# A change to a kernel

A Trainium2 kernel in raw Bass. Each change is traced through the code before it is run; then its result is given, and at the end why.

## The kernel

This version passes the check below. Parts that the changes do not touch are left out, as marked.

~~~python
from contextlib import ExitStack
import concourse.bass as bass
from concourse import mybir
F32 = mybir.dt.float32
BF16 = mybir.dt.bfloat16
F16 = mybir.dt.float16
U32 = mybir.dt.uint32
ALU = mybir.AluOpType
ACT = mybir.ActivationFunctionType
AX = mybir.AxisListType
ds = bass.ds
P = 128
BATCH, SEQ, D = 4, 256, 128
TOK = BATCH * SEQ
TILES = TOK // P
BANK = 512
EPS = 1e-5
class Tally:
    def __init__(self, engine, sem, before=0):
        self.engine, self.sem, self.n, self.before = engine, sem, 0, before
# ... lines 21 to 31 left out
    def sb(self, name, shape, dt=F32):
        return self.ctx.enter_context(self.nc.sbuf_tensor(name, shape, dt))
    def sem(self, name):
        self.sems.append(self.nc.alloc_semaphore(name=f"{self.tag}_{name}"))
        return self.sems[-1]
class Weights:
# ... lines 38 to 40 left out
    def sb(self, name, shape):
        return self.ctx.enter_context(self.nc.sbuf_tensor(name, shape, F32))
    def load(self, sp):
        for dst, src in self.pairs:
            sp.dma_start(dst, src).then_inc(self.loaded, 16)
# ... lines 46 to 51 left out
class Shared:
    def __init__(self, nc, ctx):
# ... lines 54 to 56 left out
        self.ct = r.sb("ctx_cols", [P, TOK])
        self.ident, self.ones_row = r.sb("identity", [P, P]), r.sb("ones_row", [1, P])
        self.psum = ctx.enter_context(nc.psum_tensor("banks", [P, 8, BANK], F32))
# ... lines 60 to 106 left out
def selective_scan(nc, g, a):
    with ExitStack() as ctx:
# ... lines 109 to 119 left out
        parts = r.sb("row_parts", [96, 1, TOK], BF16)
# ... lines 121 to 141 left out
        const_done, xt_psum, xt_ready, ct_psum, ct_ready = (r.sem(n) for n in (
# ... lines 143 to 158 left out
        cols = lambda h: slice(h * BANK, (h + 1) * BANK)
# ... lines 160 to 162 left out
        def _(sp):
            sp.dma_start(g.x[:], a["x"].rearrange("b (h p) c -> p (b h) c", p=P)).then_inc(loaded["x"], 16)
            sp.dma_start(w_in[:], a["L0_attn_w_in"]).then_inc(loaded["w"], 16)
            sp.dma_start(w_x[:], a["L0_attn_w_x"]).then_inc(loaded["w"], 16)
            sp.dma_start(w_dt[:], a["L0_attn_w_dt"]).then_inc(loaded["w"], 16)
            sp.dma_start(ctx_rows[:], a["ctx_1024"].rearrange("b (h p) c -> p (b h) c", p=P)).then_inc(loaded["ctx"], 16)
            g.memory.load(sp)
            sp.wait_ge(c_taken, 1)
            sp.dma_start(c_memory, c_rows[:]).then_inc(c_stored, 16)
            sp.wait_ge(c_stored, 16)
            sp.wait_ge(dt_ready, 2)
            for n in range(STATES):
                if n >= 4:
                    sp.wait_ge(hc_ready, n - 3)
                sp.dma_start(c_wide[n % 4][:], c_memory[n:n + 1, :].broadcast_to([P, TOK])).then_inc(c_wide_ready[n % 4], 16)
            g.expert.load(sp)
        @block.gpsimd
        def _(pool):
# ... lines 181 to 194 left out
            nc.gpsimd.memset(parts[:], 0.0).then_inc(const_done, 1)
# ... lines 196 to 201 left out
            nc.gpsimd.tensor_tensor(inp_left[:], inp[:], parts[0:STATES, 0, :], ALU.subtract).then_inc(inp_left_ready, 1)
# ... lines 203 to 213 left out
        def _(act):
# ... lines 215 to 219 left out
            act.wait_ge(xt_psum, 1)
            nc.scalar.copy(g.xt[:, 0:BANK], bank[0]).then_inc(xt_ready, 1)
            for h in range(2):
                act.wait_ge(u_psum, h + 1)
                nc.scalar.copy(u[:, cols(h)], bank[2 + h]).then_inc(u_ready, 1)
            for h in range(2):
                act.wait_ge(low_psum, h + 1)
                nc.scalar.copy(low[:, cols(h)], bank[4 + h][0:DT_RANK, :]).then_inc(low_ready, 1)
            steps = Tally(act, act_steps)
            for h in range(2):
                act.wait_ge(z_psum, h + 1)
                nc.scalar.activation(absz[:, cols(h)], bank[6 + h], ACT.Abs, bias=vecs[:, 0:1]).then_inc(soft_begun, 1)
# ... lines 232 to 234 left out
            for h in range(2):
                act.wait_ge(act_steps, h + 1)
                nc.scalar.activation(soft[:, cols(h)], absz[:, cols(h)], ACT.Ln, bias=1.0).then_inc(soft_ready, 1)
# ... lines 238 to 252 left out
            nc.scalar.copy(parts[32:32 + STATES, 0, :], inp_mid[:]).then_inc(inp_parts, 1)
            decays(2)
            act.wait_ge(inp_last_ready, 1)
            nc.scalar.copy(parts[64:64 + STATES, 0, :], inp_left[:]).then_inc(inp_parts_last, 1)
# ... lines 257 to 264 left out
            nc.scalar.copy(y[:, cols(1)], sums[1]).then_inc(y_left, 1)
# ... lines 266 to 269 left out
        def _(pe):
# ... lines 271 to 274 left out
            for h in range(2):
                pe.wait_ge(xt_ready, 2)
                nc.tensor.matmul(bank[2 + h], w_in[:], g.xt[:, cols(h)], start=True, stop=True).then_inc(u_psum, 1)
# ... lines 278 to 281 left out
            for h in range(2):
                pe.wait_ge(low_ready, h + 1)
                nc.tensor.matmul(bank[6 + h], w_dt[:], low[:, cols(h)], start=True, stop=True).then_inc(z_psum, 1)
# ... lines 285 to 350 left out
        def _(dve):
            steps = Tally(dve, dve_steps)
            dve.wait_ge(xt_psum, 2)
            nc.vector.tensor_copy(g.xt[:, BANK:], bank[1]).then_inc(xt_ready, 1)
# ... lines 355 to 372 left out
            for h in range(2):
                dve.wait_ge(dt_ready, h + 1)
                nc.vector.tensor_tensor(dtu[:, cols(h)], dt[:, cols(h)], u[:, cols(h)], ALU.mult).then_inc(dtu_ready, 1)
            dve.wait_ge(ct_psum, 2)
            for h in range(2):
                nc.vector.tensor_copy(g.ct[:, cols(h)], bank[6 + h]).then_inc(ct_ready, 1)
# ... lines 379 to 385 left out
            nc.vector.tensor_copy(parts[0:STATES, 0, :], inp[:]).then_inc(inp_rounded, 1)
# ... lines 387 to 394 left out
            for n in range(STATES):
                scan(n)
                if n == 1:
                    dve.wait_ge(inp_rounded, 2)
                    nc.vector.tensor_tensor(inp_left[:], inp_left[:], inp_mid[:], ALU.subtract).then_inc(inp_last_ready, 1)
            dve.wait_ge(half_summed, 1)
            nc.vector.tensor_copy(y[:, cols(0)], sums[0]).then_inc(y_cast, 1)
# ... lines 402 to 415 left out
PAIRS = HEADS // 2
# ... lines 417 to 421 left out
class MemoryWeights(Weights):
    def __init__(self, nc, ctx, a):
# ... lines 424 to 426 left out
        self.bqk = self.sb("bq_bk_cols", [P, 2, PAIRS])
# ... lines 428 to 436 left out
        half = lambda name, shape: ctx.enter_context(nc.sbuf_tensor(name, shape, F16))
# ... lines 438 to 444 left out
        self.const_done, self.mk_psum, self.mk_hi_ready = (nc.alloc_semaphore(name=f"xattn_{n}") for n in (
# ... lines 446 to 469 left out
def memory_attention(nc, g, a):
    with ExitStack() as ctx:
        r = Resources(nc, ctx, g.sems, "xattn")
        given = g.memory
        w, w_hi, wo, bo, bv, mk, mv, bqk = given.w, given.w_hi, given.wo, given.bo, given.bv, given.mk, given.mv, given.bqk
# ... lines 475 to 495 left out
        xt_psum, x_hi_ready, x_lo_ready, mk_lo_ready, x_biased = (r.sem(n) for n in (
            "xt_psum", "x_hi_ready", "x_lo_ready", "mk_lo_ready", "x_biased"))
        wqk_lo_ready, ct_lo_ready = given.wqk_lo_ready, given.ct_lo_ready
        bv_lo_ready, mv_hi_ready, mv_lo_ready, v_ones = (r.sem(n) for n in (
# ... lines 500 to 532 left out
        def wait_free(engine, what):
            s = place[what]
            if s >= 2:
                kind, i = ring[s - 2]
                engine.wait_ge(freed[kind][0], freed[kind][1](i))
        @block.sync
        def _(sp):
            sp.wait_ge(g.graph.zeroed, 3)
# ... lines 541 to 543 left out
        def _(pool):
            nc.gpsimd.memset(v_hi[:, :, :, DK], 1.0).then_inc(v_ones, 1)
            nc.gpsimd.memset(v_lo[:, :, :, DK], 0.0).then_inc(v_ones, 1)
# ... lines 547 to 555 left out
            for n in range(UN):
# ... lines 557 to 562 left out
                if n == 8:
                    pool.wait_ge(xt_psum, 2)
                    add_bias(nc, g.x, bo).then_inc(x_biased, 1)
        @block.tensor
        def _(pe):
            for t in range(TILES):
                ins = nc.tensor.transpose(banks_of(("x", 0))[:, t // 4, (t % 4) * P:(t % 4 + 1) * P], g.x[:, t, :], g.ident[:])
                if t % 4 == 3:
                    ins.then_inc(xt_psum, 1)
# ... lines 572 to 647 left out
            def values(n):
# ... lines 649 to 654 left out
                if n == 0:
                    pe.wait_ge(mv_lo_ready, 1)
                    pe.wait_ge(v_ones, 2)
# ... lines 658 to 691 left out
            for n in range(UN + 2):
# ... lines 693 to 696 left out
                if n < UN:
                    scores(n)
                    for kind, i in extras.get(n, []):
                        extra[kind](i)
# ... lines 701 to 710 left out
        def _(act):
            for j in range(2):
                act.wait_ge(xt_psum, j + 1)
                nc.scalar.copy(x_hi[:, j * BANK:(j + 1) * BANK], banks_of(("x", 0))[:, j, :]).then_inc(x_hi_ready, 1)
            def split_projections(p):
# ... lines 716 to 718 left out
                for j in range(2):
                    nc.scalar.activation(qk_hi[p % 4][:, j, :], qk_bank[:, j * SEQ:(j + 1) * SEQ], ACT.Identity,
                                         bias=bqk[:, j, p % PAIRS:p % PAIRS + 1]).then_inc(qk_hi_ready, 1)
# ... lines 722 to 746 left out
            for n in range(UN):
                exps(n)
                for kind, i in extras.get(n, []):
                    extra[kind](i)
# ... lines 751 to 759 left out
        def _(dve):
            steps = Tally(dve, steps_done)
            for j in range(2):
                dve.wait_ge(x_hi_ready, j + 1)
                nc.vector.tensor_tensor(x_lo[:, j * BANK:(j + 1) * BANK], banks_of(("x", 0))[:, j, :],
                                        x_hi[:, j * BANK:(j + 1) * BANK], ALU.subtract).then_inc(x_lo_ready, 1)
                if j == 0:
                    low = slice(DK, P)
                    nc.vector.tensor_tensor(bv_parts[low, :], bv[low, :], bv_parts[low, :], ALU.subtract)\
                        .then_inc(bv_lo_ready, 1)
            def projections_low(p):
                dve.wait_ge(qk_hi_ready, 2 * p + 2)
                for j in range(2):
                    nc.vector.scalar_tensor_tensor(qk_lo[p % 4][:, j, :], qk_bank[:, j * SEQ:(j + 1) * SEQ],
                                                   bqk[:, j, p % PAIRS:p % PAIRS + 1], qk_hi[p % 4][:, j, :],
                                                   ALU.add, ALU.subtract).then_inc(qk_lo_ready, 1)
# ... lines 776 to 781 left out
            def copy_maxima(n):
# ... lines 783 to 785 left out
                nc.vector.tensor_copy(max_row[n % 2][:], row_banks[:, 0, KEYS:BANK]).then_inc(max_row_ready, 1)
# ... lines 787 to 801 left out
            def values_low(t):
                dve.wait_ge(v_hi_ready, t + 1)
                nc.vector.tensor_tensor(v_lo[:, t, :, 0:DK].rearrange("p (f h) d -> p f h d", f=2),
                                        banks_of(("v", t)).rearrange("p f (h d) -> p f h d", d=DK),
                                        v_hi[:, t, :, 0:DK].rearrange("p (f h) d -> p f h d", f=2), ALU.subtract)\
                    .then_inc(v_lo_ready, 1)
            def residual(t):
                dve.wait_ge(y_psum, t + 1)
                if t == 0:
                    dve.wait_ge(x_biased, 1)
# ... lines 812 to 817 left out
            nc.vector.tensor_tensor(mk_lo[:].rearrange("p (f c) m -> p f (c m)", f=2), banks_of(("mk", 0)),
                                    mk_hi[:].rearrange("p (f c) m -> p f (c m)", f=2), ALU.subtract).then_inc(mk_lo_ready, 1)
# ... lines 820 to 824 left out
            for n in range(UN + 3):
# ... lines 826 to 831 left out
                if n >= 1:
                    for kind, i in extras.get(n - 1, []):
                        extra[kind](i)
# ... lines 835 to 845 left out
def add_bias(nc, x, bias):
    return nc.gpsimd.tensor_tensor(x[:], x[:], bias[:].unsqueeze(1).broadcast_to([P, TILES, D]), ALU.add)
# ... lines 848 to 867 left out
def expert_block(nc, g, a):
    with ExitStack() as ctx:
# ... lines 870 to 903 left out
        x_biased, const_done, xt_psum, xt_ready, qkv_psum, qkv_ready = (r.sem(n) for n in (
            "x_biased", "const_done", "xt_psum", "xt_ready", "qkv_psum", "qkv_ready"))
# ... lines 906 to 930 left out
        def _(sp):
            def load_expert(e, k):
                sp.dma_start(w1[k][:], a["L0_ffn_w1"].rearrange("c e h -> c (e h)")[:, ds(e * D, D)])\
# ... lines 934 to 936 left out
            with sp.Fori(1, EXPERTS // 2) as i:
                for k in range(2):
                    sp.wait_ge(he_psum, 2 * i + k - 1)
                    load_expert(2 * i + k, k)
        @block.gpsimd
        def _(pool):
# ... lines 943 to 949 left out
            pool.wait_ge(xt_psum, 2)
            nc.gpsimd.tensor_tensor(x_out[:], g.x[:], b_out[:].unsqueeze(1).broadcast_to([P, TILES, D]), ALU.add)\
                .then_inc(x_biased, 1)
            pool.wait_ge(x_biased, 1)
            nc.gpsimd.tensor_tensor(g.x[:], g.x[:], gain[:, 3, :].unsqueeze(1).broadcast_to([P, TILES, D]), ALU.add)\
                .then_inc(x_biased, 1)
# ... lines 956 to 966 left out
        def _(pe):
            transpose_rows(nc, pe, g.x, None, g.ident[:], bank[6:8], xt_psum)
# ... lines 969 to 990 left out
            def hidden(i, k, first):
# ... lines 992 to 995 left out
                for j in range(2):
                    ins = nc.tensor.matmul(bank[2 * k + j], w1[k][:], ht[:, j * BANK:(j + 1) * BANK],
# ... lines 998 to 1010 left out
            def spread_mask(e, first):
                if not first:
                    pe.wait_ge(hem_ready, e)
                for j in range(2):
                    ins = nc.tensor.matmul(bank[4 + j], pick_flat[:, ds(e * P, P)],
                                           maskt_b[:, j * BANK:(j + 1) * BANK], start=True, stop=True)
# ... lines 1017 to 1036 left out
        def _(act):
            act.wait_ge(xt_psum, 1)
            nc.scalar.copy(g.xt[:, 0:BANK], bank[6]).then_inc(xt_ready, 1)
# ... lines 1040 to 1046 left out
            nc.scalar.copy(ht[:, 0:BANK], bank[4]).then_inc(ht_ready, 1)
            act.wait_ge(lsub_ready, 1)
            nc.scalar.activation(logit[:], logit[:], ACT.Exp).then_inc(lexp_ready, 1)
            def gelus(e, k, first):
# ... lines 1051 to 1053 left out
                nc.scalar.activation(halves(he[k][:]), pair[k], ACT.Gelu, bias=b1[:, ds(e, 1)]).then_inc(he_ready, 1)
# ... lines 1055 to 1062 left out
        def _(dve):
            steps = Tally(dve, dve_steps)
            dve.wait_ge(xt_psum, 2)
            nc.vector.tensor_copy(g.xt[:, BANK:], bank[7]).then_inc(xt_ready, 1)
# ... lines 1067 to 1082 left out
            nc.vector.tensor_tensor(sc_rows, sc_rows, bc(peak), ALU.subtract).then_inc(sub_ready, 1)
# ... lines 1084 to 1098 left out
            dve.wait_ge(x_biased, 2)
# ... lines 1100 to 1108 left out
            nc.vector.tensor_copy(ht[:, BANK:], bank[5]).then_inc(ht_ready, 1)
# ... lines 1110 to 1115 left out
            nc.vector.tensor_tensor(logit[:], logit[:], bce(lmax), ALU.subtract).then_inc(lsub_ready, 1)
# ... lines 1117 to 1155 left out
GHEADS, GK = 16, 64
GPAIRS = GHEADS // 2
# ... lines 1158 to 1160 left out
class GraphWeights(Weights):
# ... lines 1162 to 1180 left out
    def zero(self):
        for z in (self.lin_t, *self.w_g):
            self.nc.gpsimd.memset(z[:], 0.0).then_inc(self.zeroed, 1)
def graph_attention(nc, g, a):
    with ExitStack() as ctx:
# ... lines 1186 to 1191 left out
        HALF = GHEADS // 2
# ... lines 1193 to 1195 left out
        ones = r.sb("g_ones", [P, P], F16)
        b_parts = r.sb("g_bias_parts", [P, 2, 2, GK], F16)
        b_low = r.sb("g_bias_low", [P, 2, GK])
        bias = [r.sb(f"g_bias_rows{l}", [P, HALF, GK], F16) for l in range(2)]
# ... lines 1200 to 1204 left out
        x_hi, x_lo = r.sb("xn_cols_hi", [P, TOK], F16), r.sb("xn_cols_lo", [P, TOK], F16)
        wqk_hi, wqk_lo = r.sb("g_wqk_hi", [P, 2, GHEADS * GK], F16), r.sb("g_wqk_lo", [P, 2, GHEADS * GK], F16)
        wv_hi, wv_lo = r.sb("g_wv_hi", [P, GHEADS * GK], F16), r.sb("g_wv_lo", [P, GHEADS * GK], F16)
        qk_hi = [r.sb(f"gqk_hi{i}", [P, 2, SEQ], F16) for i in range(2)]
        qk_lo = [r.sb(f"gqk_lo{i}", [P, 2, SEQ], F16) for i in range(2)]
        e = [r.sb(f"g_probs{i}", [P, 2, CK]) for i in range(2)]
        prod = [r.sb(f"g_diag_products{i}", [P, 2, 2, P]) for i in range(2)]
        et_hi = r.sb("g_probs_cols_hi", [P, GU, 2, CK], F16)
        et_lo = r.sb("g_probs_cols_lo", [P, GU, 2, CK], F16)
        v_hi = r.sb("g_values_hi", [P, GT, GHEADS, GW], F16)
        v_lo = r.sb("g_values_lo", [P, GT, GHEADS, GW], F16)
# ... lines 1216 to 1219 left out
        cols = [z.rearrange("p (c n) -> p c n", c=GPAIRS) for z in (
# ... lines 1221 to 1230 left out
        xh_ready, xt_psum, x_hi_ready, x_lo_ready, w_hi_ready, w_lo_ready, wq_lo_ready = (r.sem(n) for n in (
            "xh_ready", "xt_psum", "x_hi_ready", "x_lo_ready", "w_hi_ready", "w_lo_ready", "wq_lo_ready"))
        v_ones, v_psum, v_hi_ready, v_ready, v_lo_ready, diff_ready = (r.sem(n) for n in (
            "v_ones", "v_psum", "v_hi_ready", "v_ready", "v_lo_ready", "diff_ready"))
# ... lines 1235 to 1263 left out
        def _(pool):
# ... lines 1265 to 1267 left out
            steps.add(nc.gpsimd.memset(bias[0][:], 0.0))
            steps.add(nc.gpsimd.memset(bias[1][:], 0.0))
# ... lines 1270 to 1274 left out
            nc.gpsimd.tensor_tensor(wqk_lo[:, 1, :], w_qk[:, 1, :], wqk_hi[:, 1, :], ALU.subtract)\
                .then_inc(w_lo_ready, 1)
            pool.wait_ge(w_hi_ready, 3)
            nc.gpsimd.tensor_tensor(wv_lo[:], wv[:], wv_hi[:], ALU.subtract).then_inc(w_lo_ready, 1)
            nc.gpsimd.memset(v_hi[:, :, :, GK], 1.0).then_inc(v_ones, 1)
            nc.gpsimd.memset(v_lo[:, :, :, GK], 0.0).then_inc(v_ones, 1)
# ... lines 1281 to 1287 left out
            steps.step(nc.gpsimd.tensor_tensor(b_parts[:, :, 1, :], b_g[:], b_parts[:, :, 0, :], ALU.subtract))
            for l in range(2):
                for i in range(4):
                    row = slice(32 * i, 32 * i + 1)
                    nc.gpsimd.tensor_copy(bias[l][row], b_parts[row, l, i % 2, :].unsqueeze(1)
                                          .broadcast_to([1, HALF, GK])).then_inc(bias_ready, 1)
            pool.wait_ge(bias_ready, 8)
            def values_low(ch, n):
# ... lines 1296 to 1298 left out
                nc.gpsimd.tensor_tensor(v_lo[:, t, some, 0:GK], v[:, t, some, :], v_hi[:, t, some, 0:GK],
                                        ALU.subtract).then_inc(v_lo_ready, 1)
# ... lines 1301 to 1307 left out
            def normalise(n):
# ... lines 1309 to 1315 left out
                nc.gpsimd.tensor_tensor(m[:, 2 * b:2 * b + 2, some, :], on[:, 2 * b:2 * b + 2, some, :],
                                        v[:, 2 * b:2 * b + 2, some, :], ALU.subtract).then_inc(diff_ready, 1)
# ... lines 1318 to 1331 left out
        def _(pe):
# ... lines 1333 to 1349 left out
            def value_rows(ch, n):
                t, half = v_group(n)
                at, some = token(ch, t), slice(half * BANK, (half + 1) * BANK)
# ... lines 1353 to 1432 left out
            def graph_product(ch, k, l, i):
# ... lines 1434 to 1436 left out
                for h in range(2):
                    part = slice(h * GK, (h + 1) * GK)
                    nc.tensor.matmul(bank[4 + (i + h) % 3], ones[part, :], bias[l][part].rearrange("p h d -> p (h d)"),
                                     start=True, stop=False, skip_group_check=True)
                for c in range(GPAIRS):
                    for h in range(2):
                        part = slice(h * GK, (h + 1) * GK)
                        ins = nc.tensor.matmul(bank[4 + (i + h) % 3][:, c * GK:(c + 1) * GK], cols[k % 4][part, c, :],
# ... lines 1445 to 1453 left out
            def out_product(ch, k, t, by, first, last):
# ... lines 1455 to 1457 left out
                for c in range(GPAIRS):
                    ins = nc.tensor.matmul(bank[7][:, at:at + D], cols[k % 4][:, c, :], by[:, c, :],
# ... lines 1460 to 1552 left out
            transpose_rows(nc, pe, xh, None, g.ident[:], bank[4:6], xt_psum)
# ... lines 1554 to 1562 left out
            pe.wait_ge(v_ones, 2)
# ... lines 1564 to 1567 left out
        def _(act):
# ... lines 1569 to 1576 left out
            for j in range(2):
                act.wait_ge(xt_psum, j + 1)
                nc.scalar.activation(x_hi[:, j * BANK:(j + 1) * BANK], bank[4 + j], ACT.Copy, scale=gamma_in[:, 0:1])\
# ... lines 1580 to 1587 left out
            def exps(n):
# ... lines 1589 to 1592 left out
                for h in range(2):
                    for s, lo, hi in ((0, 0, 2 * P), (1, 2 * P, CK)):
                        ins = nc.scalar.activation(e[n % 2][:, h, lo:hi], bank[2 * (n % 2) + h][:, lo:hi], ACT.Exp,
                                                   bias=negmax[n % 2][:, s, h:h + 1])
# ... lines 1597 to 1606 left out
            def copy_cols(ch, k):
# ... lines 1608 to 1612 left out
                nc.scalar.copy(halves(cols[k % 4].rearrange("p c n -> p (c n)")), two_banks[k % 2])\
# ... lines 1614 to 1673 left out
        def _(dve):
# ... lines 1675 to 1681 left out
            nc.vector.scalar_tensor_tensor(wqk_lo[:, 0, :], w_qk[:, 0, :], GK ** -0.5, wqk_hi[:, 0, :], ALU.mult,
                                           ALU.subtract).then_inc(wq_lo_ready, 1)
            for j in range(2):
                some = slice(j * BANK, (j + 1) * BANK)
                dve.wait_ge(x_hi_ready, j + 1)
                nc.vector.scalar_tensor_tensor(x_lo[:, some], bank[4 + j], gamma_in[:, 0:1], x_hi[:, some], ALU.mult,
                                               ALU.subtract).then_inc(x_lo_ready, 1)
            def projections_low(n):
                dve.wait_ge(qk_hi_ready, n + 1)
                nc.vector.tensor_tensor(qk_lo[n % 2][:].rearrange("p j n -> p (j n)"), qk_bank(n),
                                        qk_hi[n % 2][:].rearrange("p j n -> p (j n)"), ALU.subtract)\
# ... lines 1693 to 1705 left out
            def split_low(n):
                dve.wait_ge(et_hi_ready, n + 1)
                nc.vector.tensor_tensor(et_lo[:, n % GU], two_banks[2][:, :, 0:CK], et_hi[:, n % GU], ALU.subtract)\
# ... lines 1709 to 1743 left out
            def feats_low(ch, t):
                dve.wait_ge(feat_ready, 3 * GT * ch + 2 * t + 2)
                nc.vector.tensor_tensor(f1_lo[:, t, :, 0:GK], f1[:, t], f1_hi[:, t, :, 0:GK], ALU.subtract)\
# ... lines 1747 to 1832 left out
NHEADS, NK = 16, 8
NW = NK + 1
class NarrowWeights(Weights):
    def __init__(self, nc, ctx, a):
        super().__init__(nc, ctx, "narrow")
        self.w, self.bqk = self.sb("n_w", [P, 4, D]), self.sb("n_bqk", [P, 2])
        self.bv, self.bo = self.sb("n_bv", [P, D]), self.sb("n_bo", [P, D])
        self.pairs = [(self.w[:, j, :], a[f"L1_xattn_W{name}"]) for j, name in enumerate("qkvo")] + [
            (self.bqk[:, 0:1], a["L1_xattn_bq"]), (self.bqk[:, 1:2], a["L1_xattn_bk"]),
            (self.bv[:], every_row(a["L1_xattn_bv"])), (self.bo[:], every_row(a["L1_xattn_bo"])),
        ]
def narrow_attention(nc, g, a):
    with ExitStack() as ctx:
        r = Resources(nc, ctx, g.sems, "narrow")
        given = g.narrow
        w, bqk, bv, bo = given.w, given.bqk, given.bv, given.bo
# ... lines 1849 to 1855 stand in the diff
        v_heads = v[:, 0:TILES * NHEADS * NW].rearrange("p (t h w) -> p t h w", t=TILES, w=NW)
# ... lines 1857 to 1862 stand in the diff
        on = r.sb("n_out", [P, TILES, D])
# ... lines 1864 to 1870 stand in the diff
        parts_ready = [r.sem(f"{name}_parts_ready") for name in "qk"]
        parts_saved = [[r.sem(f"{name}_parts_saved{half}") for half in range(2)] for name in "qk"]
        terms_ready = [r.sem(f"terms_ready{half}") for half in range(2)]
        rows_done, max_ready, diag_ready, scored, exp_ready, pv_done = (r.sem(n) for n in (
            "rows_done", "max_ready", "diag_ready", "scored", "exp_ready", "pv_done"))
        oc_ready, oc_turned, rsum_ready, on_ready, on_turned, ont_ready = (r.sem(n) for n in (
            "oc_ready", "oc_turned", "rsum_ready", "on_ready", "on_turned", "ont_ready"))
        y_psum, y_ready, dve_steps = (r.sem(n) for n in ("y_psum", "y_ready", "dve_steps"))
        bank = [g.psum[:, i, :] for i in range(8)]
        rows_pair, q_pair, k_pair, v_pair = (g.psum[:, i:i + 2, :] for i in (0, 2, 4, 6))
        score_pair = [q_pair, k_pair]
        o_bank, turn_bank = bank[6], bank[7]
        place = lambda n: (n // 2 // GROUPS, n // 2 % GROUPS, n % 2)
        half_of = lambda b: b // 2
        tokens = lambda b: slice(b % 2 * SEQ, b % 2 * SEQ + SEQ)
        head_rows = lambda hp, h: slice(32 * (2 * hp + h), 32 * (2 * hp + h) + TERMS)
        turn_after = {2 * GROUPS * b + 2 * GROUPS + 3: b for b in range(BATCH)}
        output_after = {2 * GROUPS * b + 2 * GROUPS + 5: b for b in range(BATCH)}
# ... lines 1889 to 1896 left out
                ring.append(("out", output_after[n]))
        freed = {"quad": (on_ready, lambda i: i + 1), "turn": (ont_ready, lambda i: i + 1),
                 "out": (y_ready, lambda i: QT * (i + 1))}
        block = ctx.enter_context(nc.Block())
        def wait_free(engine, what):
            at = ring.index(what)
            if at >= 1:
                kind, i = ring[at - 1]
# ... lines 1905 to 1926 stand in the diff
            nc.gpsimd.tensor_copy(ident_h[:], g.ident[:]).then_inc(consts_ready, 1)
            given.wait(pool)
            pool.wait_ge(xt_psum, 2)
            add_bias(nc, g.x, bo).then_inc(x_biased, 1)
            pool.wait_ge(consts_ready, 2)
            def spread_maxima(n):
                pool.wait_ge(max_ready, n + 1)
                if n >= 3:
# ... lines 1935 to 1937 left out
                                        max_col[n % 2][:].rearrange("p h q -> p (h q)").unsqueeze(2)
                                        .broadcast_to([P, 2 * QT, P]), ALU.mult).then_inc(diag_ready, 1)
            for n in range(STEPS):
                spread_maxima(n)
        @block.tensor
        def _(pe):
            transpose_rows(nc, pe, g.x, None, g.ident[:], bank[0:2], xt_psum)
# ... lines 1945 to 1953 stand in the diff
            ins.then_inc(v_psum, 1)
            def row_scores(n):
                b, c, hp = place(n)
# ... lines 1957 to 1963 stand in the diff
                        part = head_rows(hp, h)
                        ins = nc.tensor.matmul(rows_pair[:, h, qt * SEQ:(qt + 1) * SEQ],
                                               queries[part, c, at.start + qt * P:at.start + (qt + 1) * P],
                                               keys[part, c, at], start=True, stop=True)
                ins.then_inc(rows_done, 1)
            def scores(n):
                b, c, hp = place(n)
                if n == 0:
                    pe.wait_ge(parts_ready[0], 2)
                if n == 1:
                    pe.wait_ge(parts_ready[1], 2)
# ... lines 1975 to 1977 left out
                queries, keys = op[0][half_of(b)], op[1][half_of(b)]
# ... lines 1979 to 1991 left out
            def values(u):
                b, c = u // GROUPS, u % GROUPS
                pe.wait_ge(exp_ready, 2 * u + 2)
                if u == 0:
                    pe.wait_ge(v_ready, 2)
                    pe.wait_ge(v_ones, 2)
                else:
                    pe.wait_ge(oc_ready, u)
                for kt in range(2):
                    for j in range(GH):
                        head = ((2 * b + kt) * NHEADS + GH * c + j) * NW
# ... lines 2003 to 2013 left out
            def turn_out(b):
                wait_free(pe, ("turn", b))
                pe.wait_ge(on_ready, GROUPS * (b + 1))
# ... lines 2017 to 2037 left out
                if n in turn_after:
                    turn_out(turn_after[n])
                if n in output_after:
                    output(output_after[n])
        @block.scalar
        def _(act):
            act.wait_ge(xt_psum, 1)
# ... lines 2045 to 2056 stand in the diff
                    act.wait_ge(pv_done, (n - 4) // 2 + 1)
                nc.scalar.activation(e[n % 4][:].rearrange("p h k n -> p h (k n)"), score_pair[n % 2], ACT.Exp,
                                     scale=NK ** -0.5).then_inc(exp_ready, 1)
            def copy_quad(u):
                act.wait_ge(pv_done, u + 1)
                if u >= 2:
                    act.wait_ge(oc_turned, u - 1)
                nc.scalar.copy(oc[u % 2][:], o_bank[:, 0:SEQ]).then_inc(oc_ready, 1)
            for n in range(2 * QUADS + 3):
                if n < STEPS:
                    exps(n)
                if n % 2 == 1 and n >= 3:
                    copy_quad((n - 3) // 2)
            norm_finish(nc, act, nb, 1, rsd, g.x)
        @block.vector
        def _(dve):
            steps = Tally(dve, dve_steps)
            dve.wait_ge(xt_psum, 2)
# ... lines 2075 to 2086 stand in the diff
                                        v_pair[:, half, :].rearrange("p (t h d) -> p t h d", t=4, d=NK),
                                        bv[:].rearrange("p (h d) -> p h d", d=NK).unsqueeze(1)
                                        .broadcast_to([P, 4, NHEADS, NK]), ALU.add).then_inc(v_ready, 1)
            def maxima(n):
                dve.wait_ge(rows_done, n + 1)
                if n >= 2:
                    dve.wait_ge(diag_ready, n - 1)
                nc.vector.tensor_reduce(max_col[n % 2][:], rows_pair.rearrange("p h (q n) -> p h q n", q=QT), AX.X, ALU.max,
                                        negate=True).then_inc(max_ready, 1)
            def normalise(u):
                b, c = u // GROUPS, u % GROUPS
                dve.wait_ge(oc_turned, u + 1)
                o = turn_bank[:, 0:QT * P].rearrange("p (q j w) -> p q j w", q=QT, j=GH)
                nc.vector.reciprocal(rsum[u % 2][:], o[:, :, :, NK]).then_inc(rsum_ready, 1)
                dve.wait_ge(rsum_ready, u + 1)
                nc.vector.tensor_tensor(on[:, QT * b:QT * b + QT, c * 32:(c + 1) * 32].rearrange("p q (j d) -> p q j d", j=GH),
                                        o[:, :, :, 0:NK], rsum[u % 2][:].unsqueeze(3).broadcast_to([P, QT, GH, NK]),
# ... lines 2104 to 2108 left out
            def residual(b):
                dve.wait_ge(y_psum, b + 1)
                if b == 0:
                    dve.wait_ge(x_biased, 1)
# ... lines 2113 to 2149 left out
def quantised_ffn(nc, g, a):
    with ExitStack() as ctx:
# ... lines 2152 to 2178 left out
        xt_psum, xt_ready, h_psum, mid_ready, conv_ready, silu_ready = (r.sem(n) for n in (
            "xt_psum", "xt_ready", "h_psum", "mid_ready", "conv_ready", "silu_ready"))
# ... lines 2181 to 2195 left out
        def _(pe):
# ... lines 2197 to 2200 left out
            transpose_rows(nc, pe, xq, None, g.ident[:], bank[4:6], xt_psum)
            pe.wait_ge(w_ready, 1)
            pe.wait_ge(xt_ready, 2)
            for c in range(CHUNKS):
                if c >= 2:
                    pe.wait_ge(conv_ready, c - 1)
                for j in range(2):
                    ins = nc.tensor.matmul(bank[2 * (c % 2) + j], w1[:, c * P:(c + 1) * P],
                                           xqt[:, j * BANK:(j + 1) * BANK], start=True, stop=True)
# ... lines 2210 to 2236 left out
        def _(act):
            act.wait_ge(xt_psum, 1)
            nc.scalar.copy(xqt[:, 0:BANK], bank[4]).then_inc(xt_ready, 1)
            given.wait(act)
            for c in range(CHUNKS):
# ... lines 2242 to 2244 left out
                nc.scalar.activation(halves(conv[c % 2][:]), pair[c % 2], ACT.Identity, scale=taps[:, c, 1:2],
                                     bias=cb[:, c:c + 1]).then_inc(mid_ready, 1)
# ... lines 2247 to 2258 left out
        def _(dve):
# ... lines 2260 to 2264 left out
            def quant_scales(top, scale, back, cols):
                steps.step(nc.vector.tensor_scalar(top[:, cols], top[:, cols], LEAST, None, ALU.max))
                steps.step(nc.vector.reciprocal(scale[:, cols], top[:, cols]))
                steps.step(nc.vector.tensor_scalar(scale[:, cols], scale[:, cols], 127.0, None, ALU.mult))
                steps.step(nc.vector.reciprocal(back[:, cols], scale[:, cols]))
# ... lines 2270 to 2276 left out
            for t in range(TILES):
                ins = nc.vector.tensor_scalar(xq[:, t, :], xq[:, t, :], MAGIC, back[:, t:t + 1],
                                              ALU.subtract, ALU.mult)
# ... lines 2280 to 2284 left out
            for j, w in enumerate((w1, w2)):
                steps.step(nc.vector.tensor_scalar(w[:], w[:], wscale[:, j:j + 1], MAGIC, ALU.mult, ALU.add))
                steps.step(nc.vector.tensor_scalar(w[:], w[:], MAGIC, 1.0, ALU.subtract, ALU.min))
            steps.add(nc.vector.tensor_scalar(w2b[:], w2[:], -1.0, None, ALU.max))
            nc.vector.tensor_scalar(w1[:], w1[:], -1.0, wback[:, 0:1], ALU.max, ALU.mult).then_inc(w_ready, 1)
            dve.wait_ge(xt_psum, 2)
            nc.vector.tensor_copy(xqt[:, BANK:], bank[5]).then_inc(xt_ready, 1)
# ... lines 2292 to 2300 left out
            for grp in range(2):
                cols = slice(4 * grp, 4 * grp + 4)
                dve.wait_ge(g_psum, grp + 1)
                steps.step(nc.vector.tensor_reduce(top2[:, cols], g.psum[:, 4 * grp:4 * grp + 4, :], AX.X, ALU.max,
                                                   apply_absolute_value=True))
                quant_scales(top2, scale2, back2, cols)
# ... lines 2307 to 2311 left out
                nc.vector.tensor_scalar(hq[:, cols, :], big[:, cols, :], MAGIC, None, ALU.subtract)\
# ... lines 2313 to 2322 left out
def store(nc, g, out):
    stored = nc.alloc_semaphore(name="stored")
    with nc.Block() as block:
        @block.sync
        def _(sp):
            sp.dma_start(out.rearrange("b (h p) c -> p (b h) c", p=P), g.x[:]).then_inc(stored, 16)
            sp.wait_ge(stored, 16)
# ... lines 2330 to 2352 left out
def kernel(**inputs):
# ... lines 2354 to 2373 left out
    for name in given:
        a = _np.ascontiguousarray(given[name])
        arrays[f"in_{name}_dram"] = a
        args[name] = nc.dram_tensor(f"in_{name}_dram", a.shape, _mybir.dt.from_np(a.dtype), kind="ExternalInput").ap()
    shape, dtype = _OUTS[0]
    out = nc.dram_tensor("out_0_dram", shape, _mybir.dt.from_np(_np.dtype(dtype)), kind="ExternalOutput").ap()
# ... lines 2380 to 2382 left out
~~~

## The check

Each version is built for the chip and then run in the instruction-level simulator with its race detector on. The run must end, and the outputs must be finite and agree with the reference within bounds. A version can fail by a data race, a semaphore race, a deadlock, NaN or inf, wrong values, a read of memory that it has not written, or a refusal by the build. The simulator fills memory that was never written with NaN and refuses most reads of bytes that still belong to an earlier tile.

## Change 1, to the kernel above

~~~diff
--- before.py
+++ after.py
@@ -1849,7 +1849,7 @@
         GROUPS, GH = NHEADS // 4, 4
         QUADS, STEPS = BATCH * GROUPS, 2 * BATCH * GROUPS
         TERMS = 3 * NK
-        saved = nc.dram_tensor("narrow_parts", [2, 2, 2, P, BANK], F16, kind="Internal").ap()
+        saved = nc.dram_tensor("narrow_parts", [2, 2, NHEADS, 32, BANK], F16, kind="Internal").ap()
         parts = [[r.sb(f"n{name}_parts{half}", [P, 2, BANK], F16) for half in range(2)] for name in "qk"]
         op = [[r.sb(f"n{name}_terms{half}", [P, GROUPS, BANK], F16) for half in range(2)] for name in "qk"]
         v = r.sb("n_values", [P, TILES * NHEADS * NW + 32])
@@ -1857,6 +1857,7 @@
         e = [r.sb(f"n_probs{i}", [P, 2, QT, SEQ]) for i in range(4)]
         max_col = [r.sb(f"n_max_cols{i}", [P, 2, QT]) for i in range(2)]
         diag = [r.sb(f"n_max_diag{i}", [P, 2, QT, P], F16) for i in range(3)]
+        zero = r.sb("n_zero", [P, BANK], F16)
         ident_h, ones_h = r.sb("n_identity_h", [P, P], F16), r.sb("n_ones_h", [P, P], F16)
         oc = [r.sb(f"n_out_turned{i}", [P, SEQ]) for i in range(2)]
         rsum = [r.sb(f"n_rsum{i}", [P, QT, GH]) for i in range(2)]
@@ -1864,7 +1865,8 @@
         ont = r.sb("n_out_cols", [P, TILES, P])
         rsd = r.sb("n_rows", [P, TILES, D])
         nb = NormBuffers(r, "narrow_norm")
-        x_biased, consts_ready, v_ones, xt_psum = (r.sem(n) for n in ("x_biased", "consts_ready", "v_ones", "xt_psum"))
+        x_biased, zero_ready, consts_ready, v_ones, xt_psum = (r.sem(n) for n in (
+            "x_biased", "zero_ready", "consts_ready", "v_ones", "xt_psum"))
         xt_ready = [r.sem(f"xt_ready{half}") for half in range(2)]
         q_psum, k_psum, v_psum, q_hi_ready, k_hi_ready, v_ready = (r.sem(n) for n in (
             "q_psum", "k_psum", "v_psum", "q_hi_ready", "k_hi_ready", "v_ready"))
@@ -1905,22 +1907,24 @@
                 engine.wait_ge(freed[kind][0], freed[kind][1](i))
         @block.sync
         def _(sp):
+            sp.wait_ge(zero_ready, 1)
             for half in range(2):
                 for j in range(2):
+                    sp.dma_start(saved[j, half][:, TERMS:, :], zero[:]).then_inc(parts_saved[j][half], 16)
+            for half in range(2):
+                for j in (1, 0):
                     sp.wait_ge(parts_ready[j], half + 1)
-                    sp.dma_start(saved[j, half].rearrange("y p n -> p y n"), parts[j][half][:])\
-                        .then_inc(parts_saved[j][half], 16)
-                for j in range(2):
-                    sp.wait_ge(parts_saved[j][half], 16)
                     for t in range(3):
-                        y = int(t == 1 + j)
-                        for i in range(GH):
-                            sp.dma_start(op[j][half][32 * i + t * NK:32 * i + (t + 1) * NK, :, :],
-                                         saved[j, half, y].rearrange("(g i d) n -> i d g n", g=GROUPS, d=NK)[i])\
-                                .then_inc(terms_ready[half], 16)
+                        sp.dma_start(saved[j, half][:, t * NK:(t + 1) * NK, :],
+                                     parts[j][half][:, int(t == 1 + j), :]).then_inc(parts_saved[j][half], 16)
+                for j in (1, 0):
+                    sp.wait_ge(parts_saved[j][half], 16 * 4)
+                    sp.dma_start(op[j][half][:], saved[j, half].rearrange("(g i) s n -> (i s) g n", g=GROUPS))\
+                        .then_inc(terms_ready[half], 16)
             g.quantised.load(sp)
         @block.gpsimd
         def _(pool):
+            nc.gpsimd.memset(zero[:], 0.0).then_inc(zero_ready, 1)
             nc.gpsimd.memset(v_heads[:, :, :, NK], 1.0).then_inc(v_ones, 1)
             nc.gpsimd.memset(v[:, TILES * NHEADS * NW:], 0.0).then_inc(v_ones, 1)
             nc.gpsimd.memset(ones_h[:], 1.0).then_inc(consts_ready, 1)
@@ -1945,9 +1949,9 @@
             given.wait(pe)
             for half in range(2):
                 cols = slice(half * BANK, (half + 1) * BANK)
+                nc.tensor.matmul(k_pair[:, half, :], w[:, 1, :], g.ct[:, cols], start=True, stop=True).then_inc(k_psum, 1)
                 pe.wait_ge(xt_ready[half], 1)
                 nc.tensor.matmul(q_pair[:, half, :], w[:, 0, :], g.xt[:, cols], start=True, stop=True).then_inc(q_psum, 1)
-                nc.tensor.matmul(k_pair[:, half, :], w[:, 1, :], g.ct[:, cols], start=True, stop=True).then_inc(k_psum, 1)
             for t in range(TILES):
                 ins = nc.tensor.matmul(v_pair[:, t // 4, (t % 4) * D:(t % 4 + 1) * D], g.ct[:, t * P:(t + 1) * P],
                                        w[:, 2, :], start=True, stop=True)
@@ -1957,7 +1961,7 @@
                 if n >= 1:
                     pe.wait_ge(max_ready, n)
                 if n in (0, STEPS // 2):
-                    pe.wait_ge(terms_ready[half_of(b)], 16 * 2 * 3 * GH)
+                    pe.wait_ge(terms_ready[half_of(b)], 16 * 2)
                 queries, keys, at = op[0][half_of(b)], op[1][half_of(b)], tokens(b)
                 for qt in range(QT):
                     for h in range(2):
@@ -2045,12 +2049,12 @@
             nc.scalar.copy(g.xt[:, 0:BANK], bank[0]).then_inc(xt_ready[0], 1)
             given.wait(act)
             for half in range(2):
+                act.wait_ge(k_psum, half + 1)
+                nc.scalar.activation(parts[1][half][:, 0, :], k_pair[:, half, :], ACT.Identity, bias=bqk[:, 1:2])\
+                    .then_inc(k_hi_ready, 1)
                 act.wait_ge(q_psum, half + 1)
                 nc.scalar.activation(parts[0][half][:, 0, :], q_pair[:, half, :], ACT.Identity, bias=bqk[:, 0:1])\
                     .then_inc(q_hi_ready, 1)
-                act.wait_ge(k_psum, half + 1)
-                nc.scalar.activation(parts[1][half][:, 0, :], k_pair[:, half, :], ACT.Identity, bias=bqk[:, 1:2])\
-                    .then_inc(k_hi_ready, 1)
             def exps(n):
                 act.wait_ge(scored, n + 1)
                 if n >= 4:
@@ -2075,12 +2079,12 @@
             nc.vector.tensor_copy(g.xt[:, BANK:], bank[1]).then_inc(xt_ready[1], 1)
             given.wait(dve)
             for half in range(2):
+                dve.wait_ge(k_hi_ready, half + 1)
+                nc.vector.scalar_tensor_tensor(parts[1][half][:, 1, :], k_pair[:, half, :], bqk[:, 1:2],
+                                               parts[1][half][:, 0, :], ALU.add, ALU.subtract).then_inc(parts_ready[1], 1)
                 dve.wait_ge(q_hi_ready, half + 1)
                 nc.vector.scalar_tensor_tensor(parts[0][half][:, 1, :], q_pair[:, half, :], bqk[:, 0:1],
                                                parts[0][half][:, 0, :], ALU.add, ALU.subtract).then_inc(parts_ready[0], 1)
-                dve.wait_ge(k_hi_ready, half + 1)
-                nc.vector.scalar_tensor_tensor(parts[1][half][:, 1, :], k_pair[:, half, :], bqk[:, 1:2],
-                                               parts[1][half][:, 0, :], ALU.add, ALU.subtract).then_inc(parts_ready[1], 1)
             dve.wait_ge(v_psum, 1)
             for half in range(2):
                 nc.vector.tensor_tensor(v_heads[:, 4 * half:4 * half + 4, :, 0:NK],
~~~

### Trace

1. The diff, hunk by hunk.
   - `saved` goes from `[2, 2, 2, P, BANK]` to `[2, 2, NHEADS, 32, BANK]`, F16, in DRAM.
   - A new SBUF buffer `zero`, `[P, BANK]` F16.
   - A new semaphore `zero_ready`.
   - The sync queue waits for `zero_ready`, writes zeros to rows 24 to 31 of every head, then writes three terms per operand and half, and loads each `op[j][half]` in one DMA. The `j` order is now 1, 0.
   - The Pool queue gets a first instruction, the memset of `zero`.
   - TensorE issues the k matmul before `xt_ready[half]` and the q matmul.
   - `row_scores` waits for `16 * 2` in place of `16 * 2 * 3 * GH`.
   - ScalarE and VectorE take k before q in each half.

2. Layout of `saved`. NHEADS is 16, NK is 8, TERMS is 24, GROUPS and GH are 4. `saved[j, half]` is `[16, 32, 512]`. Term `t` writes `[:, 8t:8t+8, :]`, which is 16 x 8 x 512 = 65536 elements, from `parts[j][half][:, y, :]`, which is 128 x 512 = 65536. Partition `p` is head `p // 8`, dimension `p % 8`, so row order agrees element for element. For t=0, 1, 2 the value of `int(t == 1 + j)` is 0,1,0 for j=0 and 0,0,1 for j=1, the same choice as the removed `y`.

3. Does the DMA accept `[16, 8, 512]` against `[128, 512]`? Both sides hold the same count. On the SBUF side dim 0 remains the 128 partitions and the later dim runs inside the row, as the Trainium skill's DMA page requires. The regrouping is on the DRAM side only. A small doubt about the builder's shape check stays.

4. The load. `"(g i) s n -> (i s) g n"` has step 32*512 for `i` and 512 for `s` with count 32, so `(i s)` folds into one dim of 128 with step 512; `g` steps 4*32*512. The destination `op[j][half][:]` is `[128, 4, 512]`. Row 32i + 8t + d of group g receives head 4g + i, term t, dimension d. The removed code put `(g i d)` at index `i` into rows `32 * i + t * NK`, group g: the same place. The shapes match exactly.

5. Is every byte of `saved` written before the load? Rows 0-7, 8-15 and 16-23 come from t=0, 1, 2; rows 24-31 come from `TERMS:`. That covers all 32. `parts_saved[j][half]` receives one zero DMA and three term DMAs, 4 x 16 = 64, and the wait is `16 * 4`. The Trainium skill's DMA page warns that an intermediate count over several DMAs does not say which landed. Here the wait is for the sum of everything ever posted to that semaphore, so all four must have landed, and no other increment can stand in for a missing one.

6. Do the zero and term DMAs race with each other? They are in flight together and nothing orders them. Their rows are disjoint: for head 0 rows 24-31 against 0-7, for head 15 likewise, although the ranges interleave in flat DRAM addresses. No byte is named twice, so no order is needed. Only a detector that compared enclosing ranges would object; nothing printed says that it does.

7. The source `zero`. The memset increments `zero_ready` to 1 and `sp.wait_ge(zero_ready, 1)` precedes all four zero DMAs. Nothing writes `zero` later. A GpSimd memset to SBUF is among its ordinary operations. The growth is 1 KiB per partition; a full total cannot be formed from the printed lines, but the larger buffers of this phase amount to tens of KiB. One semaphore is added; the kernel's total cannot be counted with the allocator lines left out.

8. The term sources. `parts_ready[j] >= half + 1` is met by VectorE's low-part instruction. That instruction followed `q_hi_ready` or `k_hi_ready`, so ScalarE's high part is complete as well. For half 0 the wait is 1 and for half 1 it is 2; one engine makes both increments. Both planes of `parts` are therefore ready.

9. `terms_ready[half]` now receives two DMAs, 32, and `row_scores` waits for 32 at n = 0 and n = STEPS // 2 = 16. With place(n), n = 16 gives b = 2, hence half 1. The old total was 2*3*4*16 = 384; the constant and the producer changed together. Lines 1975 to 1977 are left out; the printed part of `scores` shows only the `parts_ready` waits of 2, whose totals are unchanged.

10. The moved k matmul. For half 0 it writes bank 4 and for half 1 bank 5. It reads `w[:, 1, :]` after `given.wait(pe)` and `g.ct`, written in the first phase; it never read `g.xt`, so `xt_ready` guarded no operand of it. Could an earlier phase still be reading bank 4? The transposes at the head of this block already read `g.x` and write banks 0 and 1 with no semaphore visible, resting on the block boundary, and bank 4 rests on the same boundary. Within the block, ScalarE and VectorE read banks 0 and 1 during the first k matmul, so the banks differ.

11. Half 1 of PE: k writes bank 5 while ScalarE or VectorE may read bank 4, then q writes bank 3 while bank 2 may be read. V goes to banks 6 and 7. No bank is shared. Row scores reuse banks 0 and 1 after `xt_ready[0]` and `xt_ready[1]`, both still waited for before the q matmuls.

12. Is there a wait cycle? PE posts k_psum 1, waits for ScalarE's `xt_ready[0]`, which needs only `xt_psum`, then posts q_psum 1. ScalarE consumes k 1, q 1, k 2, q 2, the order produced. VectorE posts `xt_ready[1]` before its first `k_hi_ready` wait, so PE's half 1 proceeds. The sync queue's order j = 1, 0 follows VectorE's order. Pool waits for nothing before the memset. The chain is acyclic.

13. PSUM reuse by scores: `scores(0)` overwrites q_pair after `parts_ready[0] >= 2`, and `scores(1)` overwrites k_pair after `parts_ready[1] >= 2`. In each half VectorE still reads after ScalarE, so these waits cover both readers.

14. Weighing. Layout, counts and order agree. The riskiest new access is the single load of `op` from rows assembled by four unordered DMAs; `sp.wait_ge(parts_saved[j][half], 16 * 4)` closes it. What remains is the builder's treatment of unequal DMA shapes and resource totals that are not visible. The forecast is a pass.

Verdict before the run: it passes the check (chance of passing: 84 in 100).

### Result

The version passed the check. It also gave the right result on a Trainium2 chip.

## Why change 1 passed

A near version produced NaN or inf:

~~~text
NonfiniteError: narrow_parts has 65536 nan elements, 25%
~~~

From that version to this one (the hunks that bear on the fault; 3 others are left out):

~~~diff
--- before.py
+++ after.py
@@ -1858,4 +1858,5 @@
         max_col = [r.sb(f"n_max_cols{i}", [P, 2, QT]) for i in range(2)]
         diag = [r.sb(f"n_max_diag{i}", [P, 2, QT, P], F16) for i in range(3)]
+        zero = r.sb("n_zero", [P, BANK], F16)
         ident_h, ones_h = r.sb("n_identity_h", [P, P], F16), r.sb("n_ones_h", [P, P], F16)
         oc = [r.sb(f"n_out_turned{i}", [P, SEQ]) for i in range(2)]
@@ -1865,5 +1866,6 @@
         rsd = r.sb("n_rows", [P, TILES, D])
         nb = NormBuffers(r, "narrow_norm")
-        x_biased, consts_ready, v_ones, xt_psum = (r.sem(n) for n in ("x_biased", "consts_ready", "v_ones", "xt_psum"))
+        x_biased, zero_ready, consts_ready, v_ones, xt_psum = (r.sem(n) for n in (
+            "x_biased", "zero_ready", "consts_ready", "v_ones", "xt_psum"))
         xt_ready = [r.sem(f"xt_ready{half}") for half in range(2)]
         q_psum, k_psum, v_psum, q_hi_ready, k_hi_ready, v_ready = (r.sem(n) for n in (
@@ -1906,12 +1908,16 @@
         @block.sync
         def _(sp):
+            sp.wait_ge(zero_ready, 1)
             for half in range(2):
                 for j in range(2):
+                    sp.dma_start(saved[j, half][:, TERMS:, :], zero[:]).then_inc(parts_saved[j][half], 16)
+            for half in range(2):
+                for j in (1, 0):
                     sp.wait_ge(parts_ready[j], half + 1)
                     for t in range(3):
                         sp.dma_start(saved[j, half][:, t * NK:(t + 1) * NK, :],
                                      parts[j][half][:, int(t == 1 + j), :]).then_inc(parts_saved[j][half], 16)
-                for j in range(2):
-                    sp.wait_ge(parts_saved[j][half], 16 * 3)
+                for j in (1, 0):
+                    sp.wait_ge(parts_saved[j][half], 16 * 4)
                     sp.dma_start(op[j][half][:], saved[j, half].rearrange("(g i) s n -> (i s) g n", g=GROUPS))\
                         .then_inc(terms_ready[half], 16)
@@ -1919,4 +1925,5 @@
         @block.gpsimd
         def _(pool):
+            nc.gpsimd.memset(zero[:], 0.0).then_inc(zero_ready, 1)
             nc.gpsimd.memset(v_heads[:, :, :, NK], 1.0).then_inc(v_ones, 1)
             nc.gpsimd.memset(v[:, TILES * NHEADS * NW:], 0.0).then_inc(v_ones, 1)
~~~

The place most easily broken is the single load `sp.dma_start(op[j][half][:], saved[j, half].rearrange(...))`. It takes all 32 rows of every head, while the three term DMAs write only `TERMS = 3 * NK` = 24 of them.

The line that keeps it right is `sp.dma_start(saved[j, half][:, TERMS:, :], zero[:])`, with `zero` filled by Pool and awaited through `zero_ready`. The wait `16 * 4` then covers one zero DMA and three term DMAs, the whole sum ever posted to that semaphore. The DMA page of the Trainium skill says that only the full count means landed data.

The near version lacked that write and waited for `16 * 3`. Its message fits: one `saved[j, half]` holds 16 x 32 x 512 = 262144 elements, and rows 24 to 31 are 16 x 8 x 512 = 65536, which is 25%. The deciding rule is that the check fills unwritten memory with NaN; it comes from the statement of the check and the message. The message names the tensor but no instruction; this load is the only printed read of `saved`.

`row_scores` reads only `head_rows`, which span 24 rows, so those printed reads do not touch the padding. What `scores` reads is left out, and no run of the near version on a chip is shown.

The trace in hindsight. The forecast was right. Step 5 decided it: "That covers all 32", with 4 x 16 = 64 against `16 * 4`; step 7 closed the source `zero`. The result settles the doubts of steps 3, 6 and 7: the builder took `[16, 8, 512]` against `[128, 512]`, the detector did not object to interleaved disjoint rows, and the space and semaphores sufficed. Steps 9 and 13 rested partly on left-out lines of `scores`, and step 10 on a block boundary for bank 4.

To carry over. When several loads of exact rows become one load of a padded DRAM layout, check that every padding row it covers is written first, and that the wait counts the padding's DMA along with the others.
